# A change to a kernel

A Trainium2 kernel in raw Bass. Each change is traced through the code before it is run; then its result is given, and at the end why.

## The inputs

The reference program's inputs, by name, type and shape:

~~~text
x: float32 [5120, 64]
adj: float32 [5120, 5120]
L0_gnn_W_u: float32 [64, 64]
L0_gnn_diag_u: float32 [2048]
L0_gnn_par_u: float32 [2]
L0_gnn_W_i: float32 [64, 64]
L0_gnn_diag_i: float32 [3072]
L0_gnn_par_i: float32 [2]
L0_gnn_ln_gamma: float32 [64]
L0_gnn_ln_beta: float32 [64]
L1_gnn_W0: float32 [64, 64]
L1_gnn_b0: float32 [64]
L1_gnn_W1: float32 [64, 64]
L1_gnn_b1: float32 [64]
L1_gnn_W2: float32 [64, 64]
L1_gnn_b2: float32 [64]
L2_gnn_t: float32 [1]
L3_gnn_W: float32 [64, 128]
~~~

## The kernel

This version passes the check below.

~~~python
import concourse.bass as bass
from concourse import mybir
from contextlib import ExitStack
N = 5120
D = 64
P = 128
C = 512
NC = N // C
TC = C // P
NT = N // P
USERS = 2048
EPS = 1e-5
SLOTS = 8
BLOCK = TC * C
THIS, NEXT, BOTH, TURN = 0, 1, 2, 3
SWEEPS = 7
UP, DOWN = list(range(NC)), list(range(NC))[::-1]
ORDER = {0: UP, 1: UP, 2: DOWN, 3: UP, 4: DOWN, 5: UP, 6: [0, 9, 1, 8, 2, 7, 3, 6, 5, 4]}
MATRIX = {0: "A", 1: "A", 2: "W", 3: "W", 4: "W", 5: "A", 6: "A", 7: None}
LAG = {1: 2, 2: 4, 3: 4, 4: 2, 5: 4, 6: 0}
LAG_SQUARE = 2
SETTLED = 3
SETTLED_END = NC - 1
EARLY = (5, 6, 7, 8, 9)
EARLY_LOADS = {(4, 3): 5, (5, 3): 6, (6, 5): 7, (7, 5): 8, (8, 5): 9}
KEPT_LOADS = {(0, 3): 0, (0, 4): 1, (0, 6): 2, (1, 1): 3, (1, 4): 4, (2, 3): 5, (3, 3): 6, (4, 3): 7, (5, 3): 8, (6, 3): 9}
W_USER, W_ITEM, W_L1_0, W_L1_1, W_L1_2, W_SELF, W_NEIGH = range(7)
PROJECT = {2: W_L1_0, 3: W_L1_1, 4: W_L1_2, 6: W_NEIGH}
V_GAMMA, V_BETA, V_B0, V_B1, V_B2 = range(5)
OPERAND = {0: 0, 1: 2, 2: 0, 3: 1, 4: 2, 5: 1, 6: 0, 7: 2}
RESIDUAL = {1: 1, 4: 0, 5: 1, 6: 0}
X_BUF = 1
def blocks_of(s):
    order = ORDER[s]
    for k, i in enumerate(order):
        done, ahead = order[:k], order[k + 1:]
        if s == 0:
            js = list(range(NC))
        elif s == 1:
            js = [i] + ahead[::-1] + done
        elif s < SWEEPS - 1:
            js = [i] + done
        else:
            js = list(range(i, NC))
        yield k, i, js, done if 0 < s < SWEEPS - 1 else []
def plan():
    steps, bufs, issue, turns = [], [], [], []
    def add(s, k, i, j, part, source, buf=None, turn=None, squared=False):
        steps.append(dict(sweep=s, I=i, J=j, part=part, n=s * NC + k, source=source, buf=buf, turn=turn,
                          squared=squared))
        q = len(steps) - 1
        if buf is not None:
            bufs[buf]["last"] = q
            bufs[buf].setdefault("use", q)
            of = bufs[buf].get("of")
            if of is not None:
                bufs[of]["last"] = max(bufs[of].get("last", 0), q)
    def load(s, i, j):
        bufs.append(dict(kind="load", s=s, I=i, J=j))
        issue.append(("slot", len(bufs) - 1))
        return len(bufs) - 1
    early = {}
    for k, i, js, _ in blocks_of(0):
        turned = [i] + ([0] if i in EARLY else [])
        natural = [j for j in js if j not in turned]
        waiting = []
        for at, j in enumerate(natural):
            buf = load(0, i, j)
            if (k, at) in KEPT_LOADS:
                issue.append(("kept", KEPT_LOADS[k, at]))
            if (k, at) in EARLY_LOADS:
                col = EARLY_LOADS[k, at]
                early[col] = load(1, 0, col)
            add(0, k, i, j, THIS, "slot", buf)
            if at in (1, 4) and turned:
                j = turned.pop(0)
                turns.append(dict(I=j, J=i, buf=None if j == i else early[i]))
                turn = len(turns) - 1
                turns[turn]["step"] = len(steps)
                add(0, k, i, j, TURN, "kept" if j == i else "slot", turns[turn]["buf"], turn)
                waiting.append((at + 2, j, turn))
            if waiting and waiting[0][0] == at:
                _, j, turn = waiting.pop(0)
                add(0, k, i, j, THIS, "turned", turn=turn)
    for s in range(1, SWEEPS):
        this_w, next_w = MATRIX[s] == "W", MATRIX[s + 1] == "W"
        lag, at = [], 0
        def due():
            while lag and at >= lag[0][0]:
                lag.pop(0)[1]()
        for k, i, js, shared in blocks_of(s):
            for j in js:
                kept = i == j
                if s == 1 and i == 0 and j in early:
                    own = early[j]
                else:
                    own = None if kept else load(s, i, j)
                here = "kept" if kept else "slot"
                both = j in shared and this_w == next_w and SETTLED <= k < SETTLED_END
                next_first = j in shared and this_w and not next_w and SETTLED <= k < SETTLED_END
                if both:
                    add(s, k, i, j, BOTH, here, own, squared=this_w)
                elif next_first:
                    add(s, k, i, j, NEXT, here, own)
                    lag.append((at + LAG_SQUARE, lambda k=k, i=i, j=j, own=own: add(s, k, i, j, THIS, "slot", own, squared=True)))
                else:
                    this = own
                    if this_w and not (own is not None and next_w):
                        bufs.append(dict(kind="square", of=own, I=i))
                        this = len(bufs) - 1
                    if SETTLED <= k < SETTLED_END and this_w and not next_w:
                        lag.append((at + LAG_SQUARE, lambda k=k, i=i, j=j, this=this: add(s, k, i, j, THIS, "slot", this, squared=True)))
                    else:
                        add(s, k, i, j, THIS, "slot" if this is not None else here, this, squared=this_w)
                    if j in shared:
                        lag.append((at + LAG[s], lambda k=k, i=i, j=j, own=own: add(s, k, i, j, NEXT, "slot", own, squared=next_w)))
                due()
                at += 1
        at += NC * NC
        due()
    ends = {}
    for q, st in enumerate(steps):
        if st["part"] != TURN:
            for part in ((THIS, NEXT) if st["part"] == BOTH else (st["part"],)):
                ends.setdefault((st["n"], part), [q, q])[1] = q
    held = [None] * SLOTS
    loads = [0] * SLOTS
    for k, b in enumerate(bufs):
        slot = min(range(SLOTS), key=lambda q: -1 if held[q] is None else bufs[held[q]]["last"])
        b["slot"], b["before"] = slot, held[slot]
        assert b["before"] is None or bufs[b["before"]]["last"] < b["use"]
        held[slot] = k
        loads[slot] += b["kind"] == "load"
        b["loads"] = loads[slot]
    return steps, bufs, issue, turns, ends
def layers_kernel(nc, out, Anat, At, x, weights, vecs, diag, par, eye):
    f32 = mybir.dt.float32
    ALU = mybir.AluOpType
    ACT = mybir.ActivationFunctionType
    AX = mybir.AxisListType
    steps, bufs, issue, turns, ends = plan()
    n_chunks = SWEEPS * NC
    squares, square_of = [], {}
    for k, st in enumerate(steps):
        buf = st["buf"]
        if st["squared"] and buf not in square_of:
            square_of[buf] = len(squares)
            if bufs[buf]["kind"] == "square":
                squares.append((bufs[buf]["of"], st["I"], buf, None))
            else:
                before = [q for q in range(k) if steps[q]["buf"] == buf]
                squares.append((buf, None, buf, before[-1] if before else None))
    def row_chunk(n):
        return ORDER[n // NC][n % NC]
    def result_of(s, i):
        return s * NC + ORDER[s].index(i)
    def needs(st):
        if st["part"] == TURN:
            return -1
        s = st["sweep"] - (st["part"] == THIS)
        return result_of(s, st["J"]) if s >= 0 else -1
    project_after = {}
    for n in range(n_chunks):
        k = ends[n, THIS][1]
        if k + 1 < len(steps) and needs(steps[k + 1]) != n:
            k += 1
        project_after.setdefault(k, []).append(n)
    this_end = {ends[n, THIS][1]: n for n in range(n_chunks)}
    next_end = {q[1]: n for (n, part), q in ends.items() if part == NEXT}
    next_number = {n: m for m, (_, n) in enumerate(sorted(next_end.items()))}
    save_after = {max(k, ends[n, THIS][1]): n for k, n in next_end.items()}
    both_chunk = {st["n"] for st in steps if st["part"] == BOTH}
    rowsum_number = {k: q for q, k in enumerate(k for k, st in enumerate(steps) if st["sweep"] == 0 and st["source"] == "slot" and st["part"] == THIS)}
    rowsum_of_buf = {steps[k]["buf"]: q for k, q in rowsum_number.items()}
    turned_use = {st["turn"]: k for k, st in enumerate(steps) if st["source"] == "turned"}
    def halves(s):
        t, x = OPERAND[s], OPERAND[s + 1]
        low, high = slice(0, D), slice(D, P)
        assert abs(t - x) == 1
        return (t, low, high) if t < x else (x, high, low)
    ctx = ExitStack()
    with ctx:
        def sb(name, shape):
            return ctx.enter_context(nc.sbuf_tensor(name, shape, f32))
        def ps(name, shape):
            return ctx.enter_context(nc.psum_tensor(name, shape, f32))
        def sem(name):
            return ctx.enter_context(nc.semaphore(name))
        slot_sb = [sb(f"slot{q}", [P, TC, C]) for q in range(SLOTS)]
        diag_sb = [sb(f"diagonal{i}", [P, TC, C]) for i in range(NC)]
        feats = sb("features", [P, NT, 3, D])
        feat = [feats[:, :, q, :] for q in range(3)]
        partial = sb("partial", [P, NC, C])
        acc_sb = [sb(f"acc_sb{q}", [P, C]) for q in range(2)]
        w_sb = sb("weights_sb", [P, 7, D])
        v_sb = sb("vectors_sb", [P, 5, D])
        dg_sb = sb("row_scale", [P, NT])
        par_sb = sb("par_sb", [P, 4])
        pp_sb = sb("par_product", [P, 2])
        eye_sb = sb("eye_sb", [P, P])
        spare = sb("rowsums_then_x3T", [P, C])
        rowsum = spare[:, 0:NC * NT].rearrange("p (c t) -> p c t", c=NC)
        rdeg = sb("rdeg", [P, NT])
        h0 = sb("work0", [P, TC, D])
        h1 = sb("work1", [P, TC, D])
        h2 = sb("work2", [P, TC, D])
        s4 = sb("row_sum", [P, TC])
        v4 = sb("row_square_sum", [P, TC])
        r4 = sb("row_rstd", [P, TC])
        minus_half = sb("minus_half", [P, TC])
        xT_sb = partial[0:D, :, :].rearrange("p c n -> p (c n)")
        turned_sb = [partial[:, q * TC:(q + 1) * TC, :] for q in range(2)]
        x3T = spare[0:D, :]
        acc = [ps(f"acc{q}", [P, C]) for q in range(2)]
        acc_next = [ps(f"acc_next{q}", [P, C]) for q in range(2)]
        nat = [ps(f"nat{q}", [P, 2, TC, D]) for q in range(2)]
        nat_halves = [b[:].rearrange("p a t d -> p (a t d)").rearrange("p (t e) -> p t e", t=TC) for b in nat]
        tr = [ps(f"transposed{q}", [P, C]) for q in range(2)]
        turn_banks = [acc_next[0], acc_next[1], tr[0], tr[1]]
        slot_loaded = [sem(f"slot{q}_loaded") for q in range(SLOTS)]
        diag_loaded = [sem(f"diagonal{i}_loaded") for i in range(NC)]
        inputs_loaded = sem("inputs_loaded")
        x_loaded = sem("x_loaded")
        x_transposed = sem("x_transposed")
        xT_copied = sem("xT_copied")
        steps_done = sem("steps_done")
        squares_done = sem("squares_done")
        rowsums_done = sem("rowsums_done")
        dense_done = sem("dense_done")
        e_ready = sem("e_ready")
        acc_copied = sem("acc_copied")
        partial_saved = sem("partial_saved")
        projected = sem("projected")
        x_ready = sem("x_ready")
        var_ready = sem("var_ready")
        rstd_ready = sem("rstd_ready")
        exponent_ready = sem("exponent_ready")
        turn_row_done = sem("turn_row_done")
        turn_row_copied = sem("turn_row_copied")
        x3_transposed = sem("x3_transposed")
        x3T_copied = sem("x3T_copied")
        dve_step = sem("dve_step")
        out_stored = sem("out_stored")
        N_INPUTS = 6
        def bcast4(ap):
            return ap.unsqueeze(2).to_broadcast([P, TC, D])
        def vec4(v):
            return v_sb[:, v, :].unsqueeze(1).to_broadcast([P, TC, D])
        dense_banks = [acc[0][:], acc[1][:], nat[0][:].rearrange("p a t d -> p (a t d)"),
                       nat[1][:].rearrange("p a t d -> p (a t d)"), acc_next[0][:]]
        block = ctx.enter_context(nc.Block())
        @block.sync
        def _(sp):
            sp.dma_start(feat[X_BUF], x).then_inc(x_loaded, 16)
            sp.dma_start(eye_sb[:], eye).then_inc(inputs_loaded, 16)
            sp.dma_start(w_sb[0:D], weights).then_inc(inputs_loaded, 16)
            sp.dma_start(w_sb[D:P], weights).then_inc(inputs_loaded, 16)
            sp.dma_start(v_sb[:], vecs).then_inc(inputs_loaded, 16)
            sp.dma_start(dg_sb[:], diag).then_inc(inputs_loaded, 16)
            sp.dma_start(par_sb[:], par).then_inc(inputs_loaded, 16)
            for what, k in issue:
                if what == "kept":
                    sp.dma_start(diag_sb[k][:], At[k, k]).then_inc(diag_loaded[k], 16)
                    continue
                b = bufs[k]
                if b["before"] is not None:
                    sp.wait_ge(steps_done, bufs[b["before"]]["last"] + 1)
                    if b["before"] in rowsum_of_buf:
                        sp.wait_ge(rowsums_done, rowsum_of_buf[b["before"]] + 1)
                source = Anat if b["s"] == 0 else At
                sp.dma_start(slot_sb[b["slot"]][:], source[b["I"], b["J"]]).then_inc(slot_loaded[b["slot"]], 16)
        @block.scalar
        def _(act):
            for g in range(NT // 8):
                for h in range(2):
                    act.wait_ge(x_transposed, 2 * g + h + 1)
                    nc.scalar.copy(xT_sb[:, (2 * g + h) * C:(2 * g + h + 1) * C], turn_banks[(2 * g + h) % 4][0:D, :]).then_inc(xT_copied, 1)
            for t in range(len(turns)):
                if t >= 2:
                    act.wait_ge(steps_done, turned_use[t - 2] + 1)
                for r in range(TC):
                    if r < TC - 1:
                        act.wait_ge(turn_row_done, t * (TC - 1) + r + 1)
                    else:
                        act.wait_ge(steps_done, turns[t]["step"] + 1)
                    tile = turns[t]["I"] * TC + r
                    nc.scalar.activation(turned_sb[t % 2][:, r, :], turn_banks[r][:], ACT.Copy,
                                         accum_out=rowsum[:, turns[t]["J"], tile:tile + 1]).then_inc(turn_row_copied, 1)
            for src, diag_i, dst, before in squares:
                if src is None:
                    act.wait_ge(diag_loaded[diag_i], 16)
                    source = diag_sb[diag_i]
                else:
                    act.wait_ge(slot_loaded[bufs[src]["slot"]], 16 * bufs[src]["loads"])
                    source = slot_sb[bufs[src]["slot"]]
                if before is not None:
                    act.wait_ge(steps_done, before + 1)
                if dst != src:
                    act.wait_ge(steps_done, bufs[bufs[dst]["before"]]["last"] + 1)
                nc.scalar.activation(slot_sb[bufs[dst]["slot"]][:], source[:], ACT.Square).then_inc(squares_done, 1)
            for c, i in enumerate(ORDER[SWEEPS - 1]):
                act.wait_ge(x_ready, (SWEEPS - 1) * NC + c + 1)
                act.dma_start(out[:, i * TC:(i + 1) * TC, :], feat[OPERAND[SWEEPS]][:, i * TC:(i + 1) * TC, :]).then_inc(out_stored, 16)
            act.wait_ge(out_stored, 16 * NC)
        @block.gpsimd
        def _(pool):
            nc.gpsimd.memset(minus_half[:], -0.5).then_inc(exponent_ready, 1)
            pool.wait_ge(exponent_ready, 1)
            for k in range(5 * NC):
                pool.wait_ge(var_ready, k + 1)
                nc.gpsimd.tensor_tensor(r4[:], v4[:], minus_half[:], ALU.pow).then_inc(rstd_ready, 1)
        @block.tensor
        def _(pe):
            pe.wait_ge(inputs_loaded, 16 * N_INPUTS)
            pe.wait_ge(x_loaded, 16)
            for c in range(NC):
                if c >= 4:
                    pe.wait_ge(xT_copied, c - 3)
                for q in range(TC):
                    last = nc.tensor.transpose(turn_banks[c % 4][0:D, q * P:(q + 1) * P], feat[X_BUF][:, c * TC + q, :], eye_sb[:])
                last.then_inc(x_transposed, 1)
            for g in range(NT // 8):
                pe.wait_ge(xT_copied, 2 * g + 2)
                for q in range(8):
                    t = 8 * g + q
                    w = W_USER if t < USERS // P else W_ITEM
                    last = nc.tensor.matmul(dense_banks[g][:, q * D:(q + 1) * D], xT_sb[:, t * P:(t + 1) * P],
                                            w_sb[0:D, w, :], start=True, stop=True)
                last.then_inc(dense_done, 1)
            pe.wait_ge(e_ready, NT // 8)
            known = 0
            for k, st in enumerate(steps):
                s, n, part = st["sweep"], st["n"], st["part"]
                first = [p for p in (THIS, NEXT) if ends.get((n, p), (None,))[0] == k]
                if needs(st) + 1 > known:
                    known = needs(st) + 1
                    pe.wait_ge(x_ready, known)
                if st["source"] == "kept":
                    pe.wait_ge(diag_loaded[st["J"]], 16)
                    a = diag_sb[st["J"]]
                elif st["source"] == "turned":
                    pe.wait_ge(turn_row_copied, (st["turn"] + 1) * TC)
                    a = turned_sb[st["turn"] % 2]
                else:
                    b = bufs[st["buf"]]
                    a = slot_sb[b["slot"]]
                    if st["squared"]:
                        pe.wait_ge(squares_done, square_of[st["buf"]] + 1)
                    else:
                        pe.wait_ge(slot_loaded[b["slot"]], 16 * b["loads"])
                if part == TURN:
                    for r in range(TC):
                        if st["turn"] > 0:
                            pe.wait_ge(turn_row_copied, (st["turn"] - 1) * TC + r + 1)
                        for q in range(TC):
                            last = nc.tensor.transpose(turn_banks[r][:, q * P:(q + 1) * P], a[:, q, r * P:(r + 1) * P], eye_sb[:])
                        if r < TC - 1:
                            last.then_inc(turn_row_done, 1)
                if THIS in first and n >= 2:
                    pe.wait_ge(acc_copied, n - 1)
                if NEXT in first:
                    m = next_number[n]
                    if m >= 2:
                        pe.wait_ge(partial_saved, m - 1)
                if part == BOTH:
                    low, _, _ = halves(s)
                    bank = acc_next[next_number[n] % 2]
                    for q in range(TC):
                        last = nc.tensor.matmul(bank[:], feats[:, st["J"] * TC + q, low:low + 2, :].rearrange("p b d -> p (b d)"), a[:, q, :],
                                                start=NEXT in first and q == 0, stop=q == TC - 1 and next_end.get(k) == n)
                elif part in (THIS, NEXT):
                    bank = acc[n % 2] if part == THIS else acc_next[next_number[n] % 2]
                    x_op = feat[OPERAND[s + part]]
                    ends_here = (this_end if part == THIS else next_end).get(k) == n
                    if part == THIS and n in both_chunk:
                        ends_here = True
                    for q in range(TC):
                        half = slice(D * (q % 2), D * (q % 2) + D)
                        last = nc.tensor.matmul(bank[half, :], x_op[:, st["J"] * TC + q, :], a[:, q, :],
                                                start=part in first and q < 2, stop=ends_here and q >= 2)
                last.then_inc(steps_done, 1)
                if s == SWEEPS - 1 and THIS in first:
                    if n > (SWEEPS - 1) * NC:
                        pe.wait_ge(x3T_copied, n - (SWEEPS - 1) * NC)
                    for q in range(TC):
                        last = nc.tensor.transpose(tr[0][0:D, q * P:(q + 1) * P], feat[OPERAND[s]][:, st["I"] * TC + q, :], eye_sb[:])
                    last.then_inc(x3_transposed, 1)
                for m in project_after.get(k, []):
                    ms = m // NC
                    pe.wait_ge(acc_copied, m + 1)
                    if m >= 2:
                        pe.wait_ge(x_ready, m - 1)
                    for q in range(TC):
                        rows_q = acc_sb[m % 2][:, q * P:(q + 1) * P]
                        if ms in PROJECT:
                            last = nc.tensor.matmul(nat[m % 2][:, 0, q, :], rows_q, w_sb[:, PROJECT[ms], :], start=True, stop=True)
                        else:
                            last = nc.tensor.transpose(nat_halves[m % 2][:, q, :], rows_q, eye_sb[:])
                    if ms == SWEEPS - 1:
                        mc = m - (SWEEPS - 1) * NC
                        pe.wait_ge(x3T_copied, mc + 1)
                        for q in range(TC):
                            last = nc.tensor.matmul(nat[m % 2][:, 1, q, :], x3T[:, q * P:(q + 1) * P],
                                                    w_sb[0:D, W_SELF, :], start=True, stop=True)
                    last.then_inc(projected, 1)
        @block.vector
        def _(dve):
            chain = [0]
            norms = [0]
            def link(ins):
                chain[0] += 1
                ins.then_inc(dve_step, 1)
                dve.wait_ge(dve_step, chain[0])
            V = nc.vector
            def centre(src):
                link(V.tensor_reduce(s4[:], src, AX.X, ALU.add))
                link(V.scalar_tensor_tensor(h1[:], bcast4(s4[:]), -1.0 / D, src, ALU.mult, ALU.add))
                link(V.tensor_tensor(h2[:], h1[:], h1[:], ALU.mult))
                norms[0] += 1
                link(V.tensor_reduce(s4[:], h2[:], AX.X, ALU.add))
                V.tensor_scalar(v4[:], s4[:], D * EPS, None, ALU.add).then_inc(var_ready, 1)
                dve.wait_ge(rstd_ready, norms[0])
            def normed(dst):
                return V.scalar_tensor_tensor(dst, h1[:], float(D) ** 0.5, bcast4(r4[:]), ALU.mult, ALU.mult)
            def finish(n):
                s = n // NC
                i = row_chunk(n)
                rows = slice(i * TC, (i + 1) * TC)
                src = nat[n % 2][:, 0]
                dst = feat[OPERAND[s + 1]][:, rows, :]
                dve.wait_ge(projected, n + 1)
                if s not in PROJECT:
                    both = nat_halves[n % 2].rearrange("p t (h d) -> p t d h", h=2)
                if s == 0:
                    last = V.tensor_reduce(dst, both, AX.X, ALU.add)
                elif s == 1:
                    link(V.tensor_reduce(h0[:], both, AX.X, ALU.add))
                    centre(h0[:])
                    link(normed(h0[:]))
                    link(V.tensor_tensor(h0[:], h0[:], vec4(V_GAMMA), ALU.mult))
                    link(V.tensor_tensor(h0[:], h0[:], vec4(V_BETA), ALU.add))
                    link(V.scalar_tensor_tensor(h0[:], feat[RESIDUAL[s]][:, rows, :], 2.0, h0[:], ALU.mult, ALU.add))
                    centre(h0[:])
                    last = normed(dst)
                elif s in (2, 3):
                    last = V.tensor_tensor(dst, src, vec4(V_B0 + s - 2), ALU.add)
                elif s == 4:
                    link(V.tensor_tensor(h0[:], src, vec4(V_B2), ALU.add))
                    link(V.tensor_tensor(h0[:], h0[:], feat[RESIDUAL[s]][:, rows, :], ALU.add))
                    centre(h0[:])
                    last = normed(dst)
                elif s == 5:
                    x2 = feat[RESIDUAL[s]][:, rows, :]
                    link(V.tensor_reduce(h0[:], both, AX.X, ALU.add))
                    link(V.tensor_tensor(h0[:], h0[:], x2, ALU.mult))
                    link(V.tensor_reduce(s4[:], h0[:], AX.X, ALU.add))
                    link(V.tensor_scalar(h2[:], x2, 0.9, 1.0, ALU.mult, ALU.add))
                    link(V.scalar_tensor_tensor(h0[:], bcast4(s4[:]), -0.01, h2[:], ALU.mult, ALU.add))
                    centre(h0[:])
                    last = normed(dst)
                else:
                    link(V.tensor_tensor(h0[:], src, bcast4(rdeg[:, rows]), ALU.mult))
                    link(V.tensor_tensor(h0[:], h0[:], nat[n % 2][:, 1], ALU.add))
                    link(V.tensor_tensor(h0[:], h0[:], feat[RESIDUAL[s]][:, rows, :], ALU.add))
                    centre(h0[:])
                    last = normed(dst)
                last.then_inc(x_ready, 1)
                dve.wait_ge(x_ready, n + 1)
            dve.wait_ge(inputs_loaded, 16 * N_INPUTS)
            link(V.tensor_tensor(pp_sb[:], par_sb[:, 0:4:2], par_sb[:, 1:4:2], ALU.mult))
            UT = USERS // P
            link(V.tensor_scalar(dg_sb[:, 0:UT], dg_sb[:, 0:UT], pp_sb[:, 0:1], None, ALU.mult))
            link(V.tensor_scalar(dg_sb[:, UT:NT], dg_sb[:, UT:NT], pp_sb[:, 1:2], None, ALU.mult))
            for g in range(NT // 8):
                rows = slice(8 * g, 8 * g + 8)
                bank = dense_banks[g].rearrange("p (t d) -> p t d", d=D)
                dve.wait_ge(dense_done, g + 1)
                link(V.tensor_tensor(bank, bank, dg_sb[:, rows].unsqueeze(2).to_broadcast([P, 8, D]), ALU.mult))
                V.tensor_tensor(feat[OPERAND[0]][:, rows, :], bank, feat[X_BUF][:, rows, :], ALU.add).then_inc(e_ready, 1)
            dve.wait_ge(e_ready, NT // 8)
            for k, st in enumerate(steps):
                s, n = st["sweep"], st["n"]
                if k in rowsum_number:
                    b = bufs[st["buf"]]
                    dve.wait_ge(slot_loaded[b["slot"]], 16 * b["loads"])
                    V.tensor_reduce(rowsum[:, st["I"], st["J"] * TC:(st["J"] + 1) * TC], slot_sb[b["slot"]][:], AX.X, ALU.add).then_inc(rowsums_done, 1)
                if this_end.get(k) == n:
                    dve.wait_ge(steps_done, k + 1)
                    if n >= 2:
                        dve.wait_ge(projected, n - 1)
                    copy = acc_sb[n % 2]
                    earlier = result_of(s - 1, row_chunk(n)) if s > 0 else None
                    if earlier in next_number:
                        dve.wait_ge(partial_saved, next_number[earlier] + 1)
                        ins = V.tensor_tensor(copy[:], acc[n % 2][:], partial[:, row_chunk(n), :], ALU.add)
                    else:
                        ins = V.tensor_copy(copy[:], acc[n % 2][:])
                    if n in both_chunk:
                        link(ins)
                        mine = halves(s)[1]
                        ins = V.tensor_tensor(copy[mine, :], copy[mine, :], acc_next[next_number[n] % 2][mine, :], ALU.add)
                    ins.then_inc(acc_copied, 1)
                    dve.wait_ge(acc_copied, n + 1)
                if k in save_after:
                    m_of = save_after[k]
                    m = next_number[m_of]
                    dve.wait_ge(steps_done, k + 1)
                    i = row_chunk(m_of)
                    if m_of in both_chunk:
                        _, mine, others = halves(s)
                        link(V.memset(partial[mine, i, :], 0.0))
                        ins = V.tensor_copy(partial[others, i, :], acc_next[m % 2][others, :])
                    else:
                        ins = V.tensor_copy(partial[:, i, :], acc_next[m % 2][:])
                    ins.then_inc(partial_saved, 1)
                if s == SWEEPS - 1 and ends[n, THIS][0] == k:
                    c = n - (SWEEPS - 1) * NC
                    dve.wait_ge(x3_transposed, c + 1)
                    dve.wait_ge(projected, n)
                    V.tensor_copy(x3T, tr[0][0:D, :]).then_inc(x3T_copied, 1)
                for m in project_after.get(k, []):
                    finish(m)
                if k == ends[NC, THIS][1]:
                    dve.wait_ge(rowsums_done, len(rowsum_number))
                    dve.wait_ge(turn_row_copied, len(turns) * TC)
                    link(V.tensor_reduce(rdeg[:], rowsum.rearrange("p c t -> p t c"), AX.X, ALU.add))
                    link(V.tensor_scalar(rdeg[:], rdeg[:], 1.0, None, ALU.add))
                    link(V.reciprocal(rdeg[:], rdeg[:]))
def kernel(**inputs):
    import numpy as np
    import concourse.bacc as bacc
    from concourse.bass_utils import run_bass_kernel_spmd
    a = {k: np.asarray(v) for k, v in inputs.items()}
    A = a["adj"]
    def blocks(m):
        return np.ascontiguousarray(m.reshape(NC, TC, P, NC, C).transpose(3, 0, 2, 1, 4))
    def tiled(v):
        return np.ascontiguousarray(np.moveaxis(v.reshape(NT, P, *v.shape[1:]), 0, 1))
    L3 = a["L3_gnn_W"]
    weights = np.ascontiguousarray(np.stack([
        a["L0_gnn_W_u"], a["L0_gnn_W_i"], a["L1_gnn_W0"].T, a["L1_gnn_W1"].T, a["L1_gnn_W2"].T,
        L3[:, :D].T, L3[:, D:].T], axis=1))
    vecs = np.ascontiguousarray(np.broadcast_to(np.stack([
        a["L0_gnn_ln_gamma"], a["L0_gnn_ln_beta"], a["L1_gnn_b0"], a["L1_gnn_b1"], a["L1_gnn_b2"]]), (P, 5, D)))
    par = np.ascontiguousarray(np.broadcast_to(np.concatenate([a["L0_gnn_par_u"], a["L0_gnn_par_i"]]), (P, 4)))
    arrays = {
        "A_natural": blocks(A), "A_transposed": blocks(A.T),
        "x": tiled(a["x"]), "weights": weights, "vecs": vecs,
        "diag": tiled(np.concatenate([a["L0_gnn_diag_u"], a["L0_gnn_diag_i"]])), "par": par,
        "eye": np.eye(P, dtype=np.float32),
    }
    nc = bacc.Bacc("TRN2", target_bir_lowering=False, num_devices=1)
    args = [nc.dram_tensor(f"in_{k}", v.shape, mybir.dt.float32, kind="ExternalInput").ap() for k, v in arrays.items()]
    out = nc.dram_tensor("out", (P, NT, D), mybir.dt.float32, kind="ExternalOutput").ap()
    layers_kernel(nc, out, *args)
    r = run_bass_kernel_spmd(nc, [{f"in_{k}": v for k, v in arrays.items()}], core_ids=[0])
    got = r.results[0]["out"]
    return np.ascontiguousarray(np.moveaxis(got, 0, 1)).reshape(N, D)
~~~

## The check

Each version is built for the chip and then run in the instruction-level simulator with its race detector on. The run must end, and the outputs must be finite and agree with the reference within bounds. A version can fail by a data race, a semaphore race, a deadlock, NaN or inf, wrong values, a read of memory that it has not written, or a refusal by the build. The simulator fills memory that was never written with NaN and refuses most reads of bytes that still belong to an earlier tile.

## Change 1, to the kernel above

~~~diff
--- before.py
+++ after.py
@@ -43,6 +43,8 @@
         else:
             js = list(range(i, NC))
         yield k, i, js, done if 0 < s < SWEEPS - 1 else []
+def blocks_shared(s, k):
+    return ORDER[s][:k] if 0 < s < SWEEPS - 1 else []
 def plan():
     steps, bufs, issue, turns = [], [], [], []
     def add(s, k, i, j, part, source, buf=None, turn=None, squared=False):
@@ -88,8 +90,12 @@
         def due():
             while lag and at >= lag[0][0]:
                 lag.pop(0)[1]()
-        for k, i, js, shared in blocks_of(s):
-            for j in js:
+        order = [(k, i, j, shared) for k, i, js, shared in blocks_of(s) for j in js]
+        if s > 1:
+            second = order.index((1, ORDER[s][1], ORDER[s][1], blocks_shared(s, 1)))
+            order.insert(0, order.pop(second))
+        for k, i, j, shared in order:
+            for _ in range(1):
                 kept = i == j
                 if s == 1 and i == 0 and j in early:
                     own = early[j]
~~~

### Trace

1. Hunks.
 - Hunk 1 adds `blocks_shared(s, k)`, which repeats the fourth item of `blocks_of`. It touches no memory.
 - Hunk 2 flattens (chunk, block) pairs into `order`. For s = 2..6 it moves chunk 1's diagonal entry to the front; the inner loop becomes a single pass. It touches step order, and through it `bufs`, `lag`, `ends`, `project_after`, the acc banks and every counted wait.

2. Does `order.index(...)` find its tuple? For s = 2..5, `js = [i] + done`, so (1, i, i, [ORDER[s][0]]) exists, and `blocks_shared` returns the equal list `ORDER[s][:1]`. For s = 6, `js = list(range(i, NC))` with i = 9 gives [9], and both shared lists are []. The index is 10, behind chunk 0's ten blocks. No ValueError arises.

3. Slots, sweep 2: DOWN gives i = 9 for k = 0 and i = 8 for k = 1. Formerly the squares of diagonals 9 and 8 were made in that order; now 8, then 9, on two adjacent steps. `assert b["before"] is None or bufs[b["before"]]["last"] < b["use"]`: the previous sweep is flushed by `at += NC * NC; due()`, so earlier holders have smaller `last` values, and the two squares take the same two slots swapped. Sweeps 3 and 4 behave alike. Sweeps 5 and 6 use A, so their diagonals need no buffer. The assert holds.

4. Does sweep 2's early step overwrite a live bank? The step has n = 21, bank acc[1], last used by chunk 19. `pe.wait_ge(acc_copied, n - 1)` waits for 20, which is chunk 19's copy. Chunk 20 uses acc[0] and waits for 19, chunk 18's copy. The early step reads J = 8, result 18, under x_ready 19. Closed by those waits.

5. Do counts stay in order for sweeps 2..5? Chunk 20 has one THIS step, now second. Chunk 21 has THIS blocks 8 and 9, so it starts first and ends third. Ends are still 20, then 21, so DVE's copy of 20 raises acc_copied to 21 and that of 21 to 22, matching `dve.wait_ge(acc_copied, n + 1)`. Chunk 19's projection falls no later than the early step, before diagonal 9 waits for x_ready 20. In sweep 5, chunk 51 holds blocks 1 and 0, chunk 50 only 0; the same pattern holds.

6. Sweep 6 differs: ORDER[6] = [0, 9, 1, ...]. Chunk 60 has ten blocks, J = 0..9. Chunk 61 has only J = 9. Once moved, chunk 61's only step is both its first and its last, call it step q; chunk 60 runs on q+1..q+10. So `this_end[q] = 61` comes before chunk 60's end at q+10.

7. PE at step q: needs result_of(5, 9) = 59, x_ready 60. Chunk 59's projection is placed no later than q: either at its own end or one step on. If the following step is a lagged NEXT, it lies before q; if it were q itself, `needs` equals 59 and no shift occurs. So PE passes, waits acc_copied 60 (chunks 0..59), and issues the matmuls into acc[1].

8. PE next meets `if s == SWEEPS - 1 and THIS in first:` with n = 61. The test `n > (SWEEPS - 1) * NC` is 61 > 60, so `pe.wait_ge(x3T_copied, 1)`. Who increments x3T_copied? Only DVE's `V.tensor_copy(x3T, ...)`, under the first step of a sweep-6 chunk; q is the first such step, so the value is 0. DVE at q has c = 1 and waits `x3_transposed` 2 beforehand. PE has issued no such transpose, and its first one lies behind this wait. That is a cycle.

9. DVE also stops earlier on the same step. At q, `this_end.get(k) == n` holds: it waits steps_done q+1, which the matmul reaches, then projected 60, which is met after chunk 59. It copies acc[1], and `ins.then_inc(acc_copied, 1)` takes 60 to 61. Then `dve.wait_ge(acc_copied, n + 1)` demands 62. DVE alone increments that semaphore, and chunk 60's copy comes later in its own program. It waits for ever.

10. Can another engine break either wait? ACT's last loop waits x_ready 61, which needs DVE. GPSIMD waits on var_ready from DVE. SP only issues loads. None touches acc_copied or x3T_copied.

11. Weighing: sweeps 2..5 survive the reordering because chunk 1 still ends after chunk 0. Sweep 6 swaps the ends of chunks 60 and 61, and two independent counted waits become unmeetable on every schedule. No race or bad read was found before that point, so the forecast is a hang at the start of sweep 6.

Verdict before the run: it deadlocks (chance of passing: 2 in 100).

### Result

The version deadlocked.

~~~text
DeadlockException: Deadlock detected!
simulate(): machine quiescent with 23 timeline(s) still parked — deadlock:
  core 0 I-1642: parked on SemWait { wait: SyncWait { sync_type: semaphore, id: 130, ant_name: Some("x_ready"), wait_mode: sem_ge_imm, wait_value: Some(61), wait_reg: None }, receive_overhead_ns: 4 }
  core 0 I-1747: parked on SemWait { wait: SyncWait { sync_type: semaphore, id: 131, ant_name: Some("var_ready"), wait_mode: sem_ge_imm, wait_value: Some(41), wait_reg: None }, receive_overhead_ns: 35 }
  core 0 I-5421: parked on SemWait { wait: SyncWait { sync_type: semaphore, id: 137, ant_name: Some("x3T_copied"), wait_mode: sem_ge_imm, wait_value: Some(1), wait_reg: None }, receive_overhead_ns: 29 }
[cut]
~~~

## Trying a fix

Step 8 found it: PE is parked on x3T_copied 1. The x_ready 61 wait is ACT's output wait from step 10, and var_ready 41 is GPSIMD's. The DVE wait of step 9 is likely among the cut lines. `if s > 1:` admits sweep 6.

~~~diff
--- before.py
+++ after.py
@@ -92,5 +92,5 @@
                 lag.pop(0)[1]()
         order = [(k, i, j, shared) for k, i, js, shared in blocks_of(s) for j in js]
-        if s > 1:
+        if 1 < s < SWEEPS - 1:
             second = order.index((1, ORDER[s][1], ORDER[s][1], blocks_shared(s, 1)))
             order.insert(0, order.pop(second))
~~~

Sweep 6 returns to its old order, so chunk 60 again starts and ends before chunk 61, and both counted waits can be met. Sweeps 2 to 5 keep the early diagonal, where chunk 1 still ends last. The 40 earlier var_ready increments show that their norms were computed. The remaining risk is a race or wrong value in those sweeps that the deadlock hid; the bank, slot and x_ready waits traced there make it small. Chance of passing: 93 in 100.

The patched version passed the check.

The run confirms that the fault lay in sweep 6's moved entry and that sweeps 2 to 5 pass reordered; the patched version was not run on a chip. The patch cures the fault and gives up only sweep 6's early diagonal. Keeping that with chunk 61's step ahead of chunk 60's would need the chunk-indexed waits of PE and DVE recounted, and ACT's output waits on x_ready too if chunk 61 finishes before chunk 60. "their norms": of the 40, 20 are sweep 1's; sweeps 2 and 3 have none. The parked DVE wait is a guess at left-out lines.

## Why change 1 failed

The rule comes from the code: counted waits assume that chunks end in index order and, in sweep 6, that they also begin in it. Before the change, `for k, i, js, shared in blocks_of(s):` kept both orders, so chunk 60 came first and skipped the wait under `if n > (SWEEPS - 1) * NC:`. A chip would hang too (not run), since the Trainium skill's hang page lists unsatisfiable semaphore waits as a cause.

The trace in hindsight. The forecast before the first run was right. Step 6 decided it, by seeing that chunk 61 holds one block and now ends before chunk 60; steps 8 and 9 turned that into two unmeetable waits. The pass of the patched version, which keeps the move in sweeps 2 to 5, bears out step 5. Step 9's wait for 62 rests on the code, as its line is not printed. The deciding steps 6, 8 and 9 hold.

To carry over. When a change reorders a work list whose consumers use counted semaphore waits, check in every sweep that chunks still end in index order, and begin in it where a wait counts their starts, above all where a moved entry is its chunk's only block.
